# A change to a kernel

A Trainium2 kernel in raw Bass. Each change is traced through the code before it is run; then its result is given, and at the end why.

## The inputs

From the reference program:

~~~python
kernel_name = 'mk_macaron_d1_jaxref_r8_b9f0d4'
~~~

The reference program's inputs, by name, type and shape:

~~~text
L0_attn_x: float32 [4, 512, 128]
L0_attn_Wq: float32 [128, 128]
L0_attn_Wv: float32 [128, 128]
L0_attn_Wo: float32 [128, 128]
L0_attn_Wg: float32 [128, 128]
L0_attn_beta: float32 [16]
L0_attn_ln_gamma: float32 [128]
L0_attn_ln_beta: float32 [128]
L0_ffn_w_router: float32 [128, 8]
L0_ffn_w1: float32 [8, 128, 512]
L0_ffn_b1: float32 [8, 512]
L0_ffn_w2: float32 [8, 512, 128]
L0_ffn_b2: float32 [8, 128]
~~~

## The kernel

This version passes the check below.

~~~python
from contextlib import ExitStack
import concourse.bass as bass
from concourse import mybir
ALU = mybir.AluOpType
ACT = mybir.ActivationFunctionType
AX_X = mybir.AxisListType.X
F32 = mybir.dt.float32
F16 = mybir.dt.float16
I32 = mybir.dt.int32
P = 128
H = 128
T = 2048
NT = T // P
SEQ = 512
NG = T // SEQ
TG = SEQ // P
E = 8
F = 512
FC = F // P
NJ = NT + E - 1
RING = 6
W1C = F + FC
EPS = 1e-5
ROUTE_FIRST = False
WARM = [10, 16, 16, 4, 0, 2, 10]
W_SCALE = 4096.0
ROUND = 1.5 * 2.0 ** 23
C_ID, C_TRI, C_ONE, C_CENTER, C_IOTA, C_DEC, C_MASK, C_TOK = 0, 128, 256, 384, 512, 640, 648, 776
C_LANE = C_TOK + NT
C_ROUND = C_LANE + 1
C_SHARE = C_ROUND + 1 + E
C_END = C_SHARE + P
A_Q, A_V, A_G, A_O, A_GAMMA, A_BETA, A_DECAY, A_ROUTER = 0, 128, 256, 384, 512, 513, 514, 515
A_END = A_ROUTER + E
def program(nc, x, w1, w2, b2, attn, const, out):
    with ExitStack() as ctx:
        def sb(name, shape, dt=F32):
            return ctx.enter_context(nc.sbuf_tensor(name, shape, dt))
        def bank(name):
            return ctx.enter_context(nc.psum_tensor(name, [P, 512], F32))
        def sem(name):
            return ctx.enter_context(nc.semaphore(name))
        def sems(name, n):
            return [sem(f"{name}{i}") for i in range(n)]
        xn_dram = nc.dram_tensor("xn_rows", [T + P, H], F32, kind="Internal").ap()
        xn_rows = xn_dram[0:T, :].rearrange("(t p) h -> p t h", p=P)
        x_rows = x.rearrange("(t p) h -> p t h", p=P)
        out_rows = out.rearrange("(t p) h -> p t h", p=P)
        X = sb("X", [P, NT, H])
        XN = sb("XN", [P, NT, H])
        XT = sb("XT", [P, NG, SEQ])
        W1 = sb("W1", [P, E, W1C])
        W2 = sb("W2", [P, E, FC * H])
        B2 = sb("B2", [P, E, H])
        AW = sb("AW", [P, A_END])
        CST = sb("CST", [P, C_END])
        ident = CST[:, C_ID:C_ID + P]
        bns = sb("bns", [P, TG, 6])
        mv = sb("mv", [P, NT, 2])
        vare = sb("vare", [P, NT])
        rstd = sb("rstd", [P, NT])
        neg_half = sb("neg_half", [P, TG])
        nmr = sb("nmr", [P, NT])
        nmean = sb("nmean", [P, NT])
        router = sb("router", [P, E])
        logits = sb("logits", [P, NT, E])
        rmax = sb("rmax", [P, NT])
        z = sb("z", [P, NT, E])
        ez = sb("ez", [P, NT, E])
        ssum = sb("ssum", [P, NT])
        prob = sb("prob", [P, NT])
        half_w = sb("half_w", [P, NT])
        w_rest = sb("w_rest", [P, NT])
        w_parts = sb("w_parts", [P, NT, 3], F16)
        tile_w = sb("tile_w", [P, NT, 3, NJ], F16)
        w_sum = sb("w_sum", [P, NJ])
        w_of_slot = sb("w_of_slot", [P, NJ])
        key = sb("key", [P, NT, E])
        kmax = sb("kmax", [P, NT])
        oh = sb("oh", [P, E, NT])
        cnt = sb("cnt", [P, E])
        run = sb("run", [P, E, NT])
        part = sb("part", [P, 2 * E, NT])
        tiles = sb("tiles", [P, 1 + E])
        ends = sb("ends", [P, 1 + E])
        base = sb("base", [P, E])
        slot = sb("slot", [P, NT])
        slot_i = sb("slot_i", [P, NT], I32)
        lane_i = sb("lane_i", [P, NT], I32)
        tile_i = sb("tile_i", [P, NT], I32)
        idle = sb("idle", [P, 512], F16)
        lane_oh = sb("lane_oh", [P, NT, P], F16)
        tile_oh = sb("tile_oh", [P, NT, NJ], F16)
        tile_tok = sb("tile_tok", [P, NT, NJ], F16)
        unused = sb("unused", [P, NJ])
        row_of_slot = sb("row_of_slot", [P, NJ], I32)
        past = sb("past", [P, NJ, E])
        exp_f = sb("exp_f", [P, NJ])
        expert_of_tile = sb("expert_of_tile", [P, NJ], I32)
        xg = sb("xg", [P, RING, H])
        xgt = sb("xgt", [P, RING, P])
        w1c = sb("w1c", [P, RING, W1C])
        hid = sb("hid", [P, 2, F])
        yb = sb("yb", [P, 2, H])
        ys = sb("ys", [P, RING, H])
        decay_t = sb("decay_t", [P, 1])
        decay = sb("decay", [P, 1])
        decay_row = sb("decay_row", [P, SEQ])
        gb_half = sb("gb_half", [P, 2])
        state = sb("state", [P, 2, SEQ])
        yq = sb("yq", [P, 2, SEQ])
        th = sb("th", [P, 2, SEQ])
        gate2 = sb("gate2", [P, 2, SEQ])
        sq = sb("sq", [P, 2, SEQ])
        dg = sb("dg", [P, 2, SEQ])
        wo_gamma = sb("wo_gamma", [P, H])
        wo_beta = sb("wo_beta", [P, H])
        vary = sb("vary", [P, 2, TG])
        rstd_y = sb("rstd_y", [P, 2, TG])
        psT = [bank("psT0"), bank("psT1")]
        psH = [bank("psH0"), bank("psH1")]
        psY = [bank("psY0"), bank("psY1")]
        psR = bank("psR")
        psX = bank("psX")
        psV, psQ, psG, psD = psH[0], psH[1], psY[0], psY[1]
        def logit_bank(k, g):
            return (psH + psY)[g] if k == 0 else psT[g % 2]
        x_in = sems("x_in", NG)
        w1_in, w2_in, b2_in, aw_in, cst_in = sem("w1_in"), sem("w2_in"), sem("b2_in"), sem("aw_in"), sem("cst_in")
        order = sem("order")
        nh_set, idle_sb = sem("nh_set"), sem("idle_sb")
        var_sb, rstd_sb, xn_sb = sems("var_sb", 3), sems("rstd_sb", 3), sems("xn_sb", 3)
        xt_ps, xt_sb = sems("xt_ps", 3), sems("xt_sb", 3)
        logit_ps, z_sb, ez_sb, cnt_sb = sems("logit_ps", 2), sems("z_sb", 2), sems("ez_sb", 2), sems("cnt_sb", 2)
        pref_ps, hot_sb, row_ps, row_sb = sems("pref_ps", 2), sems("hot_sb", 2), sems("row_ps", 2), sems("row_sb", 2)
        exp_sb, xn_out = sems("exp_sb", 2), sems("xn_out", 2)
        logit_sb = sems("logit_sb", 2)
        pow_sb, spare_out, rw_ps, rw_sb = sem("pow_sb"), sem("spare_out"), sem("rw_ps"), sem("rw_sb")
        xg_in = [sems(f"xg_in{k}_", RING) for k in range(2)]
        y_out = [sems(f"y_out{k}_", RING) for k in range(2)]
        stream_out = sems("stream_out", 2)
        x_back = sems("x_back", NG)
        oht_sb, tok_sb = sems("oht_sb", 2), sems("tok_sb", 2)
        w_hot, w_ps, b_sb = sems("w_hot", 2), sems("w_ps", 2), sems("b_sb", 2)
        xg_ps, xg_sb, w1_sb, h_ps = sems("xg_ps", 2), sems("xg_sb", 2), sems("w1_sb", 2), sems("h_ps", 2)
        h_sb, y_ps, y_sb = sems("h_sb", 2), sems("y_ps", 2), sems("y_sb", 2)
        dt_sb = sem("dt_sb")
        v_ps, q_ps, g_ps, scan_sb, yq_sb = sem("v_ps"), sem("q_ps"), sem("g_ps"), sem("scan_sb"), sem("yq_sb")
        d_ps, th_sb, gate_sb, sq_sb, dg_sb = sem("d_ps"), sem("th_sb"), sem("gate_sb"), sem("sq_sb"), sem("dg_sb")
        beta_ps = sem("beta_ps")
        vy_ps, o_ps, vy_sb, ry_sb, x2_sb = sem("vy_ps"), sem("o_ps"), sem("vy_sb"), sem("ry_sb"), sem("x2_sb")
        def place(q, r):
            return q + r // RING, r % RING
        def ring_total(r):
            return 16 * len(range(r, NJ, RING))
        block = ctx.enter_context(nc.Block())
        @block.sync
        def _(sp):
            for g in range(NG):
                sp.dma_start(X[:, g * TG:(g + 1) * TG, :], x_rows[:, g * TG:(g + 1) * TG, :]).then_inc(x_in[g], 16)
                if g == 0:
                    sp.dma_start(CST[:, :], const).then_inc(cst_in, 16)
                    sp.dma_start(AW[:, :], attn).then_inc(aw_in, 16)
            sp.dma_start(W1[:, :, :].rearrange("p e n -> p (e n)"), w1).then_inc(w1_in, 16)
            sp.wait_ge(cst_in, 16)
            sp.dma_start(xn_dram[T:T + P, :], ident).then_inc(spare_out, 16)
            def store_xn(k, g):
                sp.wait_ge(xn_sb[2 * k], g + 1)
                sp.dma_start(xn_rows[:, g * TG:(g + 1) * TG, :],
                             XN[:, g * TG:(g + 1) * TG, :]).then_inc(xn_out[k], 16)
            def store_stream(k, g):
                sp.dma_start(out_rows[:, g * TG:(g + 1) * TG, :],
                             X[:, g * TG:(g + 1) * TG, :]).then_inc(stream_out[k], 16)
            for g in range(NG):
                store_xn(0, g)
                if g < NG - 1:
                    store_stream(0, g)
            sp.dma_start(W2[:, :, :].rearrange("p e n -> p (e n)"), w2).then_inc(w2_in, 16)
            sp.wait_ge(xg_in[0][1], 16)
            store_stream(0, NG - 1)
            sp.dma_start(B2[:, :, :].rearrange("p e n -> p (e n)"), b2.partition_broadcast(P)).then_inc(b2_in, 16)
            for r in range(RING):
                sp.wait_ge(y_out[0][r], ring_total(r))
            for g in range(NG):
                sp.dma_start(X[:, g * TG:(g + 1) * TG, :], out_rows[:, g * TG:(g + 1) * TG, :]).then_inc(x_back[g], 16)
            for g in range(NG):
                sp.wait_ge(x2_sb, g + 1)
                store_stream(1, g)
                store_xn(1, g)
            for r in range(RING):
                sp.wait_ge(y_out[1][r], ring_total(r))
        @block.gpsimd
        def _(pool):
            nc.gpsimd.memset(neg_half[:, :], -0.5).then_inc(nh_set, 1)
            pool.wait_ge(nh_set, 1)
            def rsqrt_x(n, g):
                c = slice(g * TG, (g + 1) * TG)
                pool.wait_ge(var_sb[n], g + 1)
                nc.gpsimd.tensor_tensor(rstd[:, c], vare[:, c], neg_half[:, :], ALU.pow).then_inc(pow_sb, 1)
                pool.wait_ge(pow_sb, n * NG + g + 1)
                nc.gpsimd.tensor_tensor(nmr[:, c], nmean[:, c], rstd[:, c], ALU.mult).then_inc(rstd_sb[n], 1)
            def rsqrt_y(b):
                pool.wait_ge(vy_sb, b + 1)
                nc.gpsimd.tensor_tensor(rstd_y[:, b % 2, :], vary[:, b % 2, :], neg_half[:, :],
                                        ALU.pow).then_inc(ry_sb, 1)
            def tile_tokens(k):
                pool.wait_ge(oht_sb[k], 1)
                nc.gpsimd.tensor_tensor(tile_tok[:, :, :], tile_oh[:, :, :],
                                        CST[:, C_TOK:C_TOK + NT].unsqueeze(2).broadcast_to([P, NT, NJ]),
                                        ALU.mult).then_inc(tok_sb[k], 1)
                for a in range(3):
                    last = nc.gpsimd.tensor_tensor(tile_w[:, :, a, :], tile_oh[:, :, :],
                                                   w_parts[:, :, a].unsqueeze(2).broadcast_to([P, NT, NJ]), ALU.mult)
                last.then_inc(w_hot[k], 1)
            def ffn(k):
                tile_tokens(k)
                pool.wait_ge(row_sb[k], 1)
                pool.wait_ge(xn_out[k], 16 * NG)
                def gather(j):
                    if j >= RING:
                        pool.wait_ge(xg_ps[k], j - RING + 1)
                    pool.indirect_dma_start(out=xg[:, j % RING, :], out_offset=None, in_=xn_dram,
                                            in_offset=bass.IndirectOffsetOnAxis(ap=row_of_slot[:, j:j + 1], axis=0)
                                            ).then_inc(xg_in[k][j % RING], 16)
                for j in range(RING):
                    gather(j)
                for j in range(NJ):
                    pool.wait_ge(y_sb[k], j + 1)
                    if j == 0:
                        pool.wait_ge(stream_out[k], 16 * NG)
                    pool.indirect_dma_start(out=out, in_=ys[:, j % RING, :], in_offset=None,
                                            out_offset=bass.IndirectOffsetOnAxis(ap=row_of_slot[:, j:j + 1], axis=0),
                                            bounds_check=T - 1, oob_is_err=False, compute_op=ALU.add
                                            ).then_inc(y_out[k][j % RING], 16)
                    if j + RING < NJ:
                        gather(j + RING)
            for g in range(NG):
                rsqrt_x(0, g)
            pool.wait_ge(spare_out, 16)
            ffn(0)
            for g in range(NG):
                rsqrt_x(1, g)
            for b in range(NG):
                rsqrt_y(b)
                rsqrt_x(2, b)
            ffn(1)
        @block.scalar
        def _(act):
            def evacuate(n, g):
                act.wait_ge(xt_ps[n], g + 1)
                nc.scalar.copy(XT[:, g, :], psT[g % 2][:, :]).then_inc(xt_sb[n], 1)
            def softmax_exp(k):
                act.wait_ge(z_sb[k], 1)
                nc.scalar.activation(ez[:, :, :], z[:, :, :], ACT.Exp).then_inc(ez_sb[k], 1)
            def normalise(n, g):
                act.wait_ge(rstd_sb[n], g + 1)
                for t in range(g * TG, (g + 1) * TG):
                    last = nc.scalar.activation(XN[:, t, :], X[:, t, :], ACT.Identity, scale=rstd[:, t:t + 1],
                                                bias=nmr[:, t:t + 1])
                last.then_inc(xn_sb[n], 1)
            def hidden(k, j, r):
                u = r % 2
                act.wait_ge(h_ps[k], j + 1)
                act.wait_ge(w1_sb[k], j + 1)
                for c in range(FC):
                    nc.scalar.activation(hid[:, u, c * P:(c + 1) * P], psH[u][:, c * P:(c + 1) * P], ACT.Relu,
                                         bias=w1c[:, r, F + c:F + c + 1]).then_inc(h_sb[k], 1)
            def ffn(k):
                with act.Fori(0, NJ // RING) as q:
                    for r in range(RING):
                        hidden(k, q * RING + r, r)
                for j in range(NJ - NJ % RING, NJ):
                    hidden(k, j, j % RING)
            def tanh_gate(b):
                act.wait_ge(g_ps, b + 1)
                nc.scalar.activation(th[:, b % 2, :], psG[:, :], ACT.Tanh, scale=0.5).then_inc(th_sb, 1)
            def square(b):
                act.wait_ge(d_ps, b + 1)
                nc.scalar.activation(sq[:, b % 2, :], psD[:, :], ACT.Square).then_inc(sq_sb, 1)
            act.wait_ge(aw_in, 16)
            nc.scalar.activation(decay_t[:, :], AW[:, A_DECAY:A_DECAY + 1], ACT.Tanh, scale=0.5).then_inc(dt_sb, 1)
            evacuate(0, 0)
            evacuate(0, 1)
            normalise(0, 0)
            evacuate(0, 2)
            evacuate(0, 3)
            for g in range(1, NG):
                normalise(0, g)
            softmax_exp(0)
            ffn(0)
            normalise(1, 0)
            evacuate(1, 0)
            normalise(1, 1)
            evacuate(1, 1)
            tanh_gate(0)
            square(0)
            normalise(1, 2)
            tanh_gate(1)
            evacuate(1, 2)
            normalise(1, 3)
            for b in range(NG):
                if b + 1 < NG:
                    square(b + 1)
                if b + 2 < NG:
                    tanh_gate(b + 2)
                evacuate(2, b)
                if b + 3 < NG:
                    evacuate(1, b + 3)
                normalise(2, b)
            softmax_exp(1)
            ffn(1)
        @block.tensor
        def _(pe):
            def keep_warm(n, bank_):
                for _ in range(n):
                    nc.tensor.matmul(bank_[:, :], idle[:, 0:P], idle[:, :], start=True, stop=True)
            def transpose_x(n, g, bank_read=None):
                pe.wait_ge(*((x_in[g], 16), (xn_sb[1], g + 1), (x2_sb, g + 1))[n])
                source = XN if n == 1 else X
                if bank_read:
                    pe.wait_ge(*bank_read)
                for i in range(TG):
                    last = nc.tensor.transpose(psT[g % 2][:, i * P:(i + 1) * P], source[:, g * TG + i, :], ident)
                last.then_inc(xt_ps[n], 1)
            def route(k, g):
                pe.wait_ge(xt_sb[2 * k], g + 1)
                for i in range(TG):
                    last = nc.tensor.matmul(logit_bank(k, g)[:, i * E:(i + 1) * E], XT[:, g, i * P:(i + 1) * P],
                                            router[:, :], start=True, stop=True)
                last.then_inc(logit_ps[k], 1)
            def slot_table(k):
                keep_warm(WARM[5], psR)
                pe.wait_ge(cnt_sb[k], 1)
                nc.tensor.matmul(psX[:, 0:E], CST[:, C_TRI:C_TRI + P], cnt[:, :], start=True, stop=True)
                nc.tensor.matmul(psX[:, E:2 * E], CST[:, C_SHARE:C_SHARE + P], cnt[:, :],
                                 start=True, stop=True).then_inc(pref_ps[k], 1)
                keep_warm(WARM[6], psR)
                pe.wait_ge(hot_sb[k], 1)
                pe.wait_ge(tok_sb[k], 1)
                for t in range(NT):
                    last = nc.tensor.matmul(psX[:, 2 * E:2 * E + NJ], lane_oh[:, t, :], tile_tok[:, t, :],
                                            start=(t == 0), stop=(t == NT - 1))
                last.then_inc(row_ps[k], 1)
            def slot_weights(k):
                pe.wait_ge(w_hot[k], 1)
                for t in range(NT):
                    last = nc.tensor.matmul(psR[:, 0:3 * NJ], lane_oh[:, t, :],
                                            tile_w[:, t, :, :].rearrange("p a j -> p (a j)"),
                                            start=(t == 0), stop=(t == NT - 1))
                last.then_inc(w_ps[k], 1)
            def turn(k, q, r):
                q, r = place(q, r)
                pe.wait_ge(xg_in[k][r], q * 16 + 16)
                nc.tensor.transpose(psT[r % 2][:, 0:P], xg[:, r, :], ident).then_inc(xg_ps[k], 1)
            def up(k, q, r):
                q, r = place(q, r)
                j, u = q * RING + r, r % 2
                pe.wait_ge(w1_sb[k], j + 1)
                pe.wait_ge(xg_sb[k], j + 1)
                for c in range(FC):
                    last = nc.tensor.matmul(psH[u][:, c * P:(c + 1) * P], w1c[:, r, c * P:(c + 1) * P],
                                            xgt[:, r, :], start=True, stop=True)
                last.then_inc(h_ps[k], 1)
            def down(k, q, r):
                j, u = q * RING + r, r % 2
                if not isinstance(j, int) or j >= 2:
                    pe.wait_ge(b_sb[k], j - 1)
                e = pe.value_load(expert_of_tile[0:1, bass.ds(j, 1)], min_val=0, max_val=E - 1)
                for c in range(FC):
                    pe.wait_ge(h_sb[k], j * FC + (c + 1))
                    last = nc.tensor.matmul(psY[u][:, 0:H], hid[:, u, c * P:(c + 1) * P],
                                            W2[:, bass.ds(e, 1), c * H:(c + 1) * H].rearrange("p e n -> p (e n)"),
                                            start=(c == 0), stop=(c == FC - 1))
                last.then_inc(y_ps[k], 1)
            def ffn(k):
                slot_weights(k)
                keep_warm(WARM[1], psH[0])
                pe.wait_ge(exp_sb[k], 1)
                turn(k, 0, 0)
                turn(k, 0, 1)
                up(k, 0, 0)
                def steady(q, r):
                    turn(k, q, r + 2)
                    up(k, q, r + 1)
                    if k == 0 and isinstance(q, int) and q + r == 0:
                        pe.wait_ge(w2_in, 16)
                    down(k, q, r)
                rounds = (NJ - 2) // RING
                for r in range(RING):
                    steady(0, r)
                with pe.Fori(1, rounds) as q:
                    for r in range(RING):
                        steady(q, r)
                for r in range(NJ - 2 - rounds * RING):
                    steady(rounds, r)
                q, r = divmod(NJ - 2, RING)
                up(k, q, r + 1)
                down(k, q, r)
                down(k, *place(q, r + 1))
            def project(b):
                pe.wait_ge(xt_sb[1], b + 1)
                for bank_, col, sem_, free in ((psV, A_V, v_ps, scan_sb), (psQ, A_Q, q_ps, yq_sb),
                                               (psG, A_G, g_ps, gate_sb)):
                    if b:
                        pe.wait_ge(free, b)
                    nc.tensor.matmul(bank_[:, :], AW[:, col:col + H], XT[:, b, :],
                                     start=True, stop=True).then_inc(sem_, 1)
            def centre(b):
                pe.wait_ge(yq_sb, b + 1)
                if b:
                    pe.wait_ge(dg_sb, b)
                nc.tensor.matmul(psD[:, :], CST[:, C_CENTER:C_CENTER + P], yq[:, b % 2, :],
                                 start=True, stop=True).then_inc(d_ps, 1)
            def token_variance(b):
                pe.wait_ge(sq_sb, b + 1)
                pe.wait_ge(xt_sb[1], min(b + 3, NG))
                if b >= 2:
                    pe.wait_ge(logit_sb[1], b - 1)
                for i in range(TG):
                    last = nc.tensor.matmul(psT[b % 2][:, i:i + 1], sq[:, b % 2, i * P:(i + 1) * P],
                                            CST[:, C_ONE:C_ONE + 1], start=True, stop=True)
                last.then_inc(vy_ps, 1)
            def out_beta(b):
                pe.wait_ge(gate_sb, b + 1)
                if b:
                    pe.wait_ge(x2_sb, b)
                for i in range(TG):
                    last = nc.tensor.matmul(psX[:, i * P:(i + 1) * P], gate2[:, b % 2, i * P:(i + 1) * P],
                                            wo_beta[:, :], start=True, stop=True)
                last.then_inc(beta_ps, 1)
            def out_gamma(b):
                pe.wait_ge(dg_sb, b + 1)
                for i in range(TG):
                    last = nc.tensor.matmul(psR[:, i * P:(i + 1) * P], dg[:, b % 2, i * P:(i + 1) * P],
                                            wo_gamma[:, :], start=True, stop=True)
                last.then_inc(o_ps, 1)
            pe.wait_ge(idle_sb, 1)
            keep_warm(WARM[0], psR)
            pe.wait_ge(cst_in, 16)
            pe.wait_ge(aw_in, 16)
            nc.tensor.matmul(psX[:, 0:E], CST[:, C_CENTER:C_CENTER + P], AW[:, A_ROUTER:A_ROUTER + E],
                             start=True, stop=True).then_inc(rw_ps, 1)
            transpose_x(0, 0)
            transpose_x(0, 1)
            pe.wait_ge(rw_sb, 1)
            for g in range(NG):
                route(0, g)
                if g + 2 < NG:
                    transpose_x(0, g + 2, (xt_sb[0], g + 1))
            slot_table(0)
            ffn(0)
            pe.wait_ge(x_back[0], 16)
            keep_warm(WARM[2], psR)
            transpose_x(1, 0)
            keep_warm(WARM[3], psR)
            project(0)
            transpose_x(1, 1)
            centre(0)
            project(1)
            out_beta(0)
            transpose_x(1, 2, (xt_sb[1], 1))
            token_variance(0)
            out_gamma(0)
            for b in range(NG):
                if b + 1 < NG:
                    centre(b + 1)
                if b + 2 < NG:
                    project(b + 2)
                transpose_x(2, b, (vy_sb, b + 1))
                if b + 3 < NG:
                    transpose_x(1, b + 3, (xt_sb[1], b + 2))
                if b + 1 < NG:
                    out_beta(b + 1)
                if ROUTE_FIRST or b + 1 == NG:
                    route(1, b)
                if b + 1 < NG:
                    token_variance(b + 1)
                    out_gamma(b + 1)
                    if not ROUTE_FIRST:
                        route(1, b)
            slot_table(1)
            ffn(1)
        @block.vector
        def _(dve):
            steps = [0]
            def mark(ins):
                steps[0] += 1
                ins.then_inc(order, 1)
                return steps[0]
            def step(ins):
                dve.wait_ge(order, mark(ins))
            def over(ap, n):
                return ap.unsqueeze(2).broadcast_to([ap.shape[0], ap.shape[1], n])
            def rows(ap, n):
                return ap.unsqueeze(1).broadcast_to([ap.shape[0], n, ap.shape[1]])
            v = nc.vector
            def ln_stats(n, g):
                for i in range(TG):
                    last = v.bn_stats(bns[:, i, :], X[:, g * TG + i, :])
                step(last)
                for i in range(TG):
                    last = v.bn_aggr(mv[:, g * TG + i, :], bns[:, i, :])
                step(last)
                v.tensor_scalar(nmean[:, g * TG:(g + 1) * TG], mv[:, g * TG:(g + 1) * TG, 0], -1.0, None, ALU.mult)
                v.tensor_scalar(vare[:, g * TG:(g + 1) * TG], mv[:, g * TG:(g + 1) * TG, 1], EPS, None,
                                ALU.add).then_inc(var_sb[n], 1)
            def keep_logits(k, g):
                dve.wait_ge(logit_ps[k], g + 1)
                dve.wait_ge(rstd_sb[2 * k], g + 1)
                c = slice(g * TG, (g + 1) * TG)
                v.tensor_tensor(logits[:, c, :], logit_bank(k, g)[:, 0:TG * E].rearrange("p (t e) -> p t e", e=E),
                                over(rstd[:, c], E), ALU.mult).then_inc(logit_sb[k], 1)
            def routing(k):
                dve.wait_ge(logit_sb[k], NG)
                step(v.tensor_reduce(rmax[:, :], logits[:, :, :], AX_X, ALU.max))
                v.tensor_tensor(z[:, :, :], logits[:, :, :], over(rmax[:, :], E), ALU.subtract).then_inc(z_sb[k], 1)
                dve.wait_ge(z_sb[k], 1)
                step(v.scalar_tensor_tensor(key[:, :, :], z[:, :, :], 0.0, rows(CST[:, C_DEC:C_DEC + E], NT),
                                            ALU.is_equal, ALU.mult))
                step(v.tensor_reduce(kmax[:, :], key[:, :, :], AX_X, ALU.max))
                step(v.tensor_tensor(oh[:, :, :].rearrange("p e t -> p t e"), key[:, :, :], over(kmax[:, :], E),
                                     ALU.is_equal))
                v.tensor_reduce(cnt[:, :], oh[:, :, :], AX_X, ALU.add).then_inc(cnt_sb[k], 1)
                counted = mark(v.tensor_tensor_scan(run[:, :, :].rearrange("p e t -> p (e t)"),
                                                    CST[:, C_MASK:C_MASK + NT * E],
                                                    oh[:, :, :].rearrange("p e t -> p (e t)"), 0.0, ALU.mult, ALU.add))
                dve.wait_ge(ez_sb[k], 1)
                summed = mark(v.tensor_reduce(ssum[:, :], ez[:, :, :], AX_X, ALU.add))
                dve.wait_ge(order, counted)
                v.tensor_tensor(part[:, 0:E, :], run[:, :, :], oh[:, :, :], ALU.mult)
                dve.wait_ge(order, summed)
                inverted = mark(v.reciprocal(prob[:, :], ssum[:, :]))
                dve.wait_ge(pref_ps[k], 1)
                rounded = mark(v.tensor_scalar(tiles[:, 1:1 + E], psX[:, E:2 * E], 0.5 - 0.5 / P, ROUND, ALU.add, ALU.add))
                dve.wait_ge(order, inverted)
                weighted = mark(v.tensor_scalar(half_w[:, :], prob[:, :], 0.5 * W_SCALE, None, ALU.mult))
                dve.wait_ge(order, rounded)
                added = mark(v.tensor_tensor_scan(ends[:, :], CST[:, C_ROUND:C_ROUND + 1 + E], tiles[:, :], 0.0,
                                                  ALU.add, ALU.add))
                dve.wait_ge(order, weighted)
                first = mark(v.tensor_copy(w_parts[:, :, 0], half_w[:, :]))
                dve.wait_ge(order, added)
                based = mark(v.scalar_tensor_tensor(base[:, :], ends[:, 0:E], float(P), psX[:, 0:E], ALU.mult, ALU.add))
                dve.wait_ge(order, first)
                rest = mark(v.tensor_tensor(w_rest[:, :], half_w[:, :], w_parts[:, :, 0], ALU.subtract))
                dve.wait_ge(order, based)
                placed = mark(v.tensor_tensor(part[:, E:2 * E, :], oh[:, :, :], over(base[:, :], NT), ALU.mult))
                dve.wait_ge(order, rest)
                second = mark(v.tensor_copy(w_parts[:, :, 1], w_rest[:, :]))
                dve.wait_ge(order, placed)
                slotted = mark(v.tensor_reduce(slot[:, :], part[:, :, :].rearrange("p e t -> p t e"), AX_X, ALU.add))
                dve.wait_ge(order, second)
                v.tensor_tensor(w_parts[:, :, 2], w_rest[:, :], w_parts[:, :, 1], ALU.subtract)
                dve.wait_ge(order, slotted)
                step(v.tensor_scalar(slot_i[:, :], slot[:, :], -1.0, None, ALU.add))
                v.tensor_scalar(tile_i[:, :], slot_i[:, :], 7, None, ALU.logical_shift_right)
                step(v.tensor_scalar(lane_i[:, :], slot_i[:, :], P - 1, None, ALU.bitwise_and))
                v.tensor_tensor(tile_oh[:, :, :], rows(CST[:, C_IOTA:C_IOTA + NJ], NT), over(tile_i[:, :], NJ),
                                ALU.is_equal).then_inc(oht_sb[k], 1)
                v.tensor_tensor(lane_oh[:, :, :], rows(CST[:, C_IOTA:C_IOTA + P], NT), over(lane_i[:, :], P),
                                ALU.is_equal).then_inc(hot_sb[k], 1)
                step(v.tensor_tensor(past[:, :, :], rows(ends[:, 1:1 + E], NJ), over(CST[:, C_IOTA:C_IOTA + NJ], E),
                                     ALU.is_le))
                step(v.tensor_reduce(exp_f[:, :], past[:, :, :], AX_X, ALU.add))
                v.tensor_scalar(expert_of_tile[:, :], exp_f[:, :], float(E - 1), None, ALU.min).then_inc(exp_sb[k], 1)
                dve.wait_ge(row_ps[k], 1)
                step(v.tensor_scalar(unused[:, :], psX[:, 2 * E:2 * E + NJ], 0.0, CST[:, C_LANE:C_LANE + 1],
                                     ALU.is_equal, ALU.mult))
                v.scalar_tensor_tensor(row_of_slot[:, :], psX[:, 2 * E:2 * E + NJ], float(T), unused[:, :],
                                       ALU.add, ALU.add).then_inc(row_sb[k], 1)
            def expert(j):
                return dve.value_load(expert_of_tile[0:1, bass.ds(j, 1)], min_val=0, max_val=E - 1)
            def fetch_w1(k, q, r):
                q, r = place(q, r)
                e = expert(q * RING + r)
                v.tensor_copy(w1c[:, r, :], W1[:, bass.ds(e, 1), :].rearrange("p e n -> p (e n)")
                              ).then_inc(w1_sb[k], 1)
            def fetch_x(k, q, r):
                q, r = place(q, r)
                dve.wait_ge(xg_ps[k], q * RING + (r + 1))
                v.tensor_copy(xgt[:, r, :], psT[r % 2][:, 0:P]).then_inc(xg_sb[k], 1)
            def finish(k, q, r):
                e = expert(q * RING + r)
                if not isinstance(q, int) or q:
                    dve.wait_ge(y_out[k][r], q * 16)
                elif k + r == 0:
                    dve.wait_ge(b2_in, 16)
                dve.wait_ge(y_ps[k], q * RING + (r + 1))
                v.tensor_tensor(yb[:, r % 2, :], psY[r % 2][:, 0:H],
                                B2[:, bass.ds(e, 1), :].rearrange("p e n -> p (e n)"), ALU.add).then_inc(b_sb[k], 1)
                dve.wait_ge(b_sb[k], q * RING + (r + 1))
                weight = w_of_slot[:, bass.ds(q * RING + r, 1)]
                v.tensor_tensor(ys[:, r, :], yb[:, r % 2, :], weight.broadcast_to([P, H]), ALU.mult).then_inc(y_sb[k], 1)
            def ffn(k):
                dve.wait_ge(exp_sb[k], 1)
                for r in range(3):
                    fetch_w1(k, 0, r)
                dve.wait_ge(w_ps[k], 1)
                step(v.tensor_reduce(w_sum[:, :], psR[:, 0:3 * NJ].rearrange("p (a j) -> p j a", a=3), AX_X, ALU.add))
                step(v.tensor_scalar(w_of_slot[:, :], w_sum[:, :], 1.0 / W_SCALE, None, ALU.mult))
                fetch_x(k, 0, 0)
                fetch_x(k, 0, 1)
                def steady(q, r):
                    fetch_x(k, q, r + 2)
                    s = q * RING + r
                    if not isinstance(s, int) or s > RING - 3:
                        dve.wait_ge(h_ps[k], s - (RING - 4))
                        dve.wait_ge(h_sb[k], FC * s - FC * (RING - 4))
                    fetch_w1(k, q, r + 3)
                    finish(k, q, r)
                rounds = (NJ - 3) // RING
                for r in range(RING):
                    steady(0, r)
                with dve.Fori(1, rounds) as q:
                    for r in range(RING):
                        steady(q, r)
                for r in range(NJ - 3 - rounds * RING):
                    steady(rounds, r)
                for s in range(NJ - 3, NJ):
                    if s + 2 < NJ:
                        fetch_x(k, *divmod(s + 2, RING))
                    finish(k, *divmod(s, RING))
            def stream_stats(b):
                dve.wait_ge(x_back[b], 16)
                ln_stats(1, b)
            def attend(b):
                u = b % 2
                dve.wait_ge(v_ps, b + 1)
                v.tensor_tensor_scan(state[:, u, :], decay_row[:, :], psV[:, :], 0.0,
                                     ALU.mult, ALU.add).then_inc(scan_sb, 1)
                dve.wait_ge(scan_sb, b + 1)
                dve.wait_ge(q_ps, b + 1)
                v.tensor_tensor(yq[:, u, :], psQ[:, :], state[:, u, :], ALU.mult).then_inc(yq_sb, 1)
                dve.wait_ge(th_sb, b + 1)
                v.scalar_tensor_tensor(gate2[:, u, :], th[:, u, :], 1.0, psG[:, :], ALU.add,
                                       ALU.mult).then_inc(gate_sb, 1)
            def gate(b):
                u = b % 2
                dve.wait_ge(gate_sb, b + 1)
                dve.wait_ge(d_ps, b + 1)
                dve.wait_ge(sq_sb, b + 1)
                v.tensor_tensor(dg[:, u, :], psD[:, :], gate2[:, u, :], ALU.mult).then_inc(dg_sb, 1)
            def var_y(b):
                dve.wait_ge(vy_ps, b + 1)
                v.tensor_scalar(vary[:, b % 2, :], psT[b % 2][:, 0:TG], 1.0 / H, EPS, ALU.mult,
                                ALU.add).then_inc(vy_sb, 1)
            def add_attention(b):
                dve.wait_ge(o_ps, b + 1)
                dve.wait_ge(beta_ps, b + 1)
                dve.wait_ge(ry_sb, b + 1)
                for i in range(TG):
                    t = b * TG + i
                    last = v.scalar_tensor_tensor(X[:, t, :], psR[:, i * P:(i + 1) * P], rstd_y[:, b % 2, i:i + 1],
                                                  X[:, t, :], ALU.mult, ALU.add)
                step(last)
                chunk = X[:, b * TG:(b + 1) * TG, :].rearrange("p t h -> p (t h)")
                v.tensor_tensor(chunk, chunk, psX[:, :], ALU.add).then_inc(x2_sb, 1)
                dve.wait_ge(x2_sb, b + 1)
                ln_stats(2, b)
            v.memset(idle[:, :], 0.0).then_inc(idle_sb, 1)
            v.memset(tiles[:, 0:1], ROUND)
            for g in range(NG):
                dve.wait_ge(x_in[g], 16)
                ln_stats(0, g)
                if g == 0:
                    dve.wait_ge(rw_ps, 1)
                    v.tensor_copy(router[:, :], psX[:, 0:E]).then_inc(rw_sb, 1)
            dve.wait_ge(cst_in, 16)
            for g in range(NG):
                keep_logits(0, g)
            routing(0)
            dve.wait_ge(w1_in, 16)
            ffn(0)
            dve.wait_ge(dt_sb, 1)
            v.tensor_scalar(decay[:, :], decay_t[:, :], 0.5, 0.5, ALU.mult, ALU.add)
            v.memset(decay_row[:, :], 1.0)
            step(v.tensor_scalar(gb_half[:, :], AW[:, A_GAMMA:A_GAMMA + 2], 0.5, None, ALU.mult))
            v.tensor_scalar(decay_row[:, :], decay_row[:, :], decay[:, 0:1], None, ALU.mult)
            v.tensor_scalar(wo_gamma[:, :], AW[:, A_O:A_O + H], gb_half[:, 0:1], None, ALU.mult)
            step(v.tensor_scalar(wo_beta[:, :], AW[:, A_O:A_O + H], gb_half[:, 1:2], None, ALU.mult))
            for g in range(NG):
                stream_stats(g)
            attend(0)
            gate(0)
            for b in range(NG):
                var_y(b)
                if b + 1 < NG:
                    attend(b + 1)
                add_attention(b)
                if b:
                    keep_logits(1, b - 1)
                if b + 1 < NG:
                    gate(b + 1)
            keep_logits(1, NG - 1)
            routing(1)
            ffn(1)
def kernel(**inputs):
    import numpy as np
    import concourse.bacc as bacc
    from concourse.bass_utils import run_bass_kernel_spmd
    a = {n: np.asarray(v) for n, v in inputs.items()}
    w1 = a["L0_ffn_w1"].transpose(1, 0, 2)
    b1 = a["L0_ffn_b1"].reshape(E, FC, P).transpose(2, 0, 1)
    w2 = a["L0_ffn_w2"].reshape(E, FC, P, H).transpose(2, 0, 1, 3)
    attn = np.concatenate([a["L0_attn_Wq"].T, a["L0_attn_Wv"].T, a["L0_attn_Wg"].T, a["L0_attn_Wo"].T,
                           a["L0_attn_ln_gamma"][:, None], a["L0_attn_ln_beta"][:, None],
                           np.repeat(a["L0_attn_beta"], H // a["L0_attn_beta"].shape[0])[:, None],
                           a["L0_ffn_w_router"]], axis=1)
    const = np.zeros((P, C_END), np.float32)
    const[:, C_ID:C_ID + P] = np.eye(P)
    const[:, C_TRI:C_TRI + P] = np.triu(np.ones((P, P)), 1)
    const[:, C_ONE:C_ONE + P] = 1.0
    const[:, C_CENTER:C_CENTER + P] = np.eye(P) - 1.0 / H
    const[:, C_IOTA:C_IOTA + P] = np.arange(P)
    const[:, C_DEC:C_DEC + E] = E - np.arange(E)
    const[:, C_MASK:C_MASK + NT * E] = np.tile(np.arange(NT) > 0, E)
    const[:, C_TOK:C_TOK + NT] = np.arange(P)[:, None] + P * np.arange(NT) - T
    const[:, C_LANE] = np.arange(P)
    const[:, C_ROUND:C_ROUND + 1 + E] = -ROUND
    const[:, C_SHARE:C_SHARE + P] = 1.0 / P
    arrays = {
        "x": np.ascontiguousarray(a["L0_attn_x"].reshape(T, H)),
        "w1": np.ascontiguousarray(np.concatenate([w1, b1], axis=2).reshape(P, E * W1C)),
        "w2": np.ascontiguousarray(w2.reshape(P, E * F)),
        "b2": np.ascontiguousarray(a["L0_ffn_b2"].reshape(E * H)),
        "attn": np.ascontiguousarray(attn),
        "const": const,
    }
    nc = bacc.Bacc("TRN2", target_bir_lowering=False, num_devices=1)
    args = [nc.dram_tensor(n, v.shape, mybir.dt.from_np(v.dtype), kind="ExternalInput").ap()
            for n, v in arrays.items()]
    out = nc.dram_tensor("out", (T, H), F32, kind="ExternalOutput").ap()
    program(nc, *args, out)
    r = run_bass_kernel_spmd(nc, [arrays], core_ids=[0])
    return r.results[0]["out"].reshape(a["L0_attn_x"].shape)
~~~

## The check

Each version is built for the chip and then run in the instruction-level simulator with its race detector on. The run must end, and the outputs must be finite and agree with the reference within bounds. A version can fail by a data race, a semaphore race, a deadlock, NaN or inf, wrong values, a read of memory that it has not written, or a refusal by the build. The simulator fills memory that was never written with NaN and refuses most reads of bytes that still belong to an earlier tile.

## Change 1, to the kernel above

~~~diff
--- before.py
+++ after.py
@@ -18,7 +18,7 @@
 F = 512
 FC = F // P
 NJ = NT + E - 1
-RING = 6
+RING = 8
 W1C = F + FC
 EPS = 1e-5
 ROUTE_FIRST = False
@@ -142,7 +142,7 @@
         x_back = sems("x_back", NG)
         oht_sb, tok_sb = sems("oht_sb", 2), sems("tok_sb", 2)
         w_hot, w_ps, b_sb = sems("w_hot", 2), sems("w_ps", 2), sems("b_sb", 2)
-        xg_ps, xg_sb, w1_sb, h_ps = sems("xg_ps", 2), sems("xg_sb", 2), sems("w1_sb", 2), sems("h_ps", 2)
+        xg_ps, xg_sb, h_ps = sems("xg_ps", 2), sems("xg_sb", 2), sems("h_ps", 2)
         h_sb, y_ps, y_sb = sems("h_sb", 2), sems("y_ps", 2), sems("y_sb", 2)
         dt_sb = sem("dt_sb")
         v_ps, q_ps, g_ps, scan_sb, yq_sb = sem("v_ps"), sem("q_ps"), sem("g_ps"), sem("scan_sb"), sem("yq_sb")
@@ -261,7 +261,6 @@
             def hidden(k, j, r):
                 u = r % 2
                 act.wait_ge(h_ps[k], j + 1)
-                act.wait_ge(w1_sb[k], j + 1)
                 for c in range(FC):
                     nc.scalar.activation(hid[:, u, c * P:(c + 1) * P], psH[u][:, c * P:(c + 1) * P], ACT.Relu,
                                          bias=w1c[:, r, F + c:F + c + 1]).then_inc(h_sb[k], 1)
@@ -355,7 +354,6 @@
             def up(k, q, r):
                 q, r = place(q, r)
                 j, u = q * RING + r, r % 2
-                pe.wait_ge(w1_sb[k], j + 1)
                 pe.wait_ge(xg_sb[k], j + 1)
                 for c in range(FC):
                     last = nc.tensor.matmul(psH[u][:, c * P:(c + 1) * P], w1c[:, r, c * P:(c + 1) * P],
@@ -363,8 +361,6 @@
                 last.then_inc(h_ps[k], 1)
             def down(k, q, r):
                 j, u = q * RING + r, r % 2
-                if not isinstance(j, int) or j >= 2:
-                    pe.wait_ge(b_sb[k], j - 1)
                 e = pe.value_load(expert_of_tile[0:1, bass.ds(j, 1)], min_val=0, max_val=E - 1)
                 for c in range(FC):
                     pe.wait_ge(h_sb[k], j * FC + (c + 1))
@@ -385,17 +381,18 @@
                     if k == 0 and isinstance(q, int) and q + r == 0:
                         pe.wait_ge(w2_in, 16)
                     down(k, q, r)
-                rounds = (NJ - 2) // RING
-                for r in range(RING):
-                    steady(0, r)
-                with pe.Fori(1, rounds) as q:
-                    for r in range(RING):
+                steady(0, 0)
+                steady(0, 1)
+                rounds = (NJ - 4) // RING
+                with pe.Fori(0, rounds) as q:
+                    for r in range(2, 2 + RING):
                         steady(q, r)
-                for r in range(NJ - 2 - rounds * RING):
-                    steady(rounds, r)
+                for j in range(2 + rounds * RING, NJ - 2):
+                    steady(*divmod(j, RING))
                 q, r = divmod(NJ - 2, RING)
                 up(k, q, r + 1)
                 down(k, q, r)
+                pe.wait_ge(b_sb[k], NJ - 2)
                 down(k, *place(q, r + 1))
             def project(b):
                 pe.wait_ge(xt_sb[1], b + 1)
@@ -573,15 +570,14 @@
             def fetch_w1(k, q, r):
                 q, r = place(q, r)
                 e = expert(q * RING + r)
-                v.tensor_copy(w1c[:, r, :], W1[:, bass.ds(e, 1), :].rearrange("p e n -> p (e n)")
-                              ).then_inc(w1_sb[k], 1)
+                v.tensor_copy(w1c[:, r, :], W1[:, bass.ds(e, 1), :].rearrange("p e n -> p (e n)"))
             def fetch_x(k, q, r):
                 q, r = place(q, r)
                 dve.wait_ge(xg_ps[k], q * RING + (r + 1))
                 v.tensor_copy(xgt[:, r, :], psT[r % 2][:, 0:P]).then_inc(xg_sb[k], 1)
             def finish(k, q, r):
                 e = expert(q * RING + r)
-                if not isinstance(q, int) or q:
+                if q:
                     dve.wait_ge(y_out[k][r], q * 16)
                 elif k + r == 0:
                     dve.wait_ge(b2_in, 16)
@@ -602,20 +598,10 @@
                 fetch_x(k, 0, 1)
                 def steady(q, r):
                     fetch_x(k, q, r + 2)
-                    s = q * RING + r
-                    if not isinstance(s, int) or s > RING - 3:
-                        dve.wait_ge(h_ps[k], s - (RING - 4))
-                        dve.wait_ge(h_sb[k], FC * s - FC * (RING - 4))
                     fetch_w1(k, q, r + 3)
                     finish(k, q, r)
-                rounds = (NJ - 3) // RING
-                for r in range(RING):
-                    steady(0, r)
-                with dve.Fori(1, rounds) as q:
-                    for r in range(RING):
-                        steady(q, r)
-                for r in range(NJ - 3 - rounds * RING):
-                    steady(rounds, r)
+                for j in range(NJ - 3):
+                    steady(*divmod(j, RING))
                 for s in range(NJ - 3, NJ):
                     if s + 2 < NJ:
                         fetch_x(k, *divmod(s + 2, RING))
~~~

### Trace

1. Hunks in order.
 - `RING` 6→8: `xg`, `xgt`, `w1c`, `ys` grow to 8 slots; `xg_in`, `y_out` grow to 8 semaphores per layer.
 - `w1_sb` is no longer created.
 - `hidden`: the `w1_sb` wait goes; it reads `w1c` bias columns.
 - `up`: the `w1_sb` wait goes; it reads `w1c`, `xgt` and writes `psH`.
 - `down`: the `b_sb >= j-1` wait goes; it writes `psY`.
 - PE `ffn`: two peeled trips, `Fori(0, rounds)` over r = 2..9, a remainder, and one `b_sb` wait before the last `down`.
 - `fetch_w1`: no increment.
 - `finish`: the test becomes `if q:`.
 - DVE `steady`: the `h_ps` and `h_sb` waits go, and the loop is fully unrolled.

2. Space. `NJ` = 16+8-1 = 23. `w1c` is 8·516·4 = 16512 B per partition; `xg`, `xgt` and `ys` are 4096 B each. Growth is 4128 + 3·1024 = 7200 B. The large tensors (X, XN, XT 24576; W1 16512; W2 16384; B2 4096; AW and CST 5812; rings 28800; attention buffers about 27.6 KB; hid and yb 5120; routing about 14 KB) come to roughly 143 KB, far below about 208 KiB. Semaphores total about 130 of the 256 on the core, of which some are reserved.

3. Loop coverage on PE. `steady(0,0)` and `steady(0,1)` do j = 0, 1. `rounds` = 19//8 = 2, so the loop does j = q·8+r for q = 0, 1 and r = 2..9, that is 2..17. The remainder is `range(18, 21)`: 18, 19, 20. The tail has `divmod(21, 8)` = (2,5): `up` 22, `down` 21, `down` 22. `turn` reaches 22 in steady(20). Every index occurs once.

4. Can r = 8 or 9 index out of range? `turn` and `up` call `place`, so r+2 = 11 becomes (q+1, 3), with wait (q+1)·16+16. `down` does not call `place`, but uses r only in j and in `u = r % 2`; 8 is even, so parity matches j. Nothing leaves the ring. The `w2_in` wait is still taken in `steady(0,0)`, the only call with int q and q+r = 0.

5. ACT: `Fori(0, 23//8)` covers 0..15, then `range(16, 23)` with `j % RING`. `ring_total(7)` = 16·len(range(7,23,8)) = 32, matching scatters 7 and 15; the other slots total 48.

6. Does `up(j)` see `w1c` written? DVE issues w1(0), w1(1), w1(2), then x(0), x(1); steady(s) issues x(s+2), w1(s+3), finish(s). For j = 3: w1(3) is in steady(0), x(3) in steady(1). For j = 22: w1(22) is in steady(19), x(22) in the s = 20 tail. So w1(j) always precedes x(j), whose copy increments `xg_sb`. Does the later increment cover the earlier write? The Trainium skill's PSUM page says the queue is strict FIFO, and its VectorE page says that the next op does not start until the pipe empties, but warns that the flush is not a data-visibility fence for an immediately following dependent read. Here the reader is on PE and waits on a completion increment from a later DVE instruction, with at least one full copy after w1(j). `nmean`, whose write has no increment and which GpSimd reads after `var_sb`, rests on the same relation. `pe.wait_ge(xg_sb[k], j + 1)` closes the read.

7. The ACT bias read follows: `h_ps >= j+1` is incremented by matmuls issued after that `xg_sb` wait. The order is transitive through PE.

8. Overwrite of `w1c`. steady(s) writes slot (s+3)%8, last used by j = s-5. First case s = 5: w1(8) over slot 0. Immediately before, `fetch_x` waits `xg_ps >= s+3`, meaning `turn(s+2)` completed. PE issued it in its steady(s), after `up(s)` and `down(s-1)`. The Trainium skill's TensorE page states that MATMULs start and complete in program order, so `up(s-5)` is finished. `down(s-1)` waited `h_sb >= (s-1)*4+4`, so ACT has done hidden(s-1) and, in order, hidden(s-5). For s = 5 the wait is xg_ps >= 8, after down(4), while only hidden(0) is needed. For s = 19 the same distance holds with hidden(14). The deleted `h_ps`/`h_sb` waits were implied.

9. LDWEIGHTS may be pulled ahead of in-flight matmuls. Could it read `w1c` before its wait? The `xg_sb` wait stands before the matmul pair in the queue, and weights of an earlier `up` were necessarily loaded before its matmul ended. This gives no early overwrite either.

10. Overwrite of `psY`. `down(j)` writes bank j%2, read by finish(j-2). Before it, `up(j+1)` waited `xg_sb >= j+2`, produced by x(j+1) in DVE steady(j-1), behind finish(j-2). For j = 2: xg_sb >= 4 means x(3), behind finish(0). For j = 20: x(21) in steady(19), behind finish(18). For j = 21: `up(22)` waits 23, x(22) stands behind finish(19). For j = 22 no further `up` exists; finish(20) makes `b_sb` 21, and `pe.wait_ge(b_sb[k], NJ - 2)` waits exactly 21.

11. `psT`: `turn(j+2)` follows `up(j)`, which waited `xg_sb >= j+1`, so x(j) has been read. `psH`: `up(j+1)` follows `down(j-1)`, which waited for all four of hidden(j-1). `hid`: hidden(j) waits `up(j)`, queued after `down(j-2)`. `xgt`: x(s+2) overwrites j = s-6, finished by the same `turn`.

12. `xg` and `ys`. gather(8) waits `xg_ps >= 1`; gather(22) waits 15, i.e. turn(14). Each slot semaphore therefore has one DMA in flight. finish(8) waits `y_out[k][0] >= 16`; finish(16) waits 32. In `finish` q is now always an int, so `if q:` decides correctly; q = 0, r = 0, k = 0 still waits `b2_in`.

13. Is there a cycle? turn(8) needs gather(8), which Pool issues after scatter 0, after `y_sb >= 1`, which needs down(0); PE reaches turn(8) only after down(5). The only scatter that DVE finish(8) waits for directly is scatter 0. The tail `b_sb >= 21` needs finish(20), which needs down(20), already issued. No cycle. SP waits `xg_in[0][1] >= 16` before the stream store that scatter 0 needs, and gather 1 precedes it on Pool.

14. Layer 1 reuse of `w1c` slots comes after attention, whose DVE waits depend on PE and ACT work issued after all of ffn(0). The unrolled DVE path uses `value_load` with int offsets, a form already used by peeled trips; each value lives briefly. The printed code does not show how the builder allocates them.

15. Every removed wait is implied by another chain, and no fault is found. The riskiest access is the `w1c` read without its own increment, closed by `pe.wait_ge(xg_sb[k], j + 1)`; next is the last `psY` write, closed by the `b_sb` wait at 21. The forecast is a pass.

Verdict before the run: it passes the check (chance of passing: 90 in 100).

### Result

The version passed the check.

## Why change 1 passed

A near version failed with a data race:

~~~text
PsumBankConflict: PSUM bank conflict (core 0): PE WRITE(psY0) and the earlier DVE READ(psY0) both use PSUM bank 4, partitions 0-31, and nothing orders them: the earlier instruction is DVE instruction #166 and engine PE is only synchronized with DVE instructions through #165.
Prior Instruction I-3270 : DVE TensorTensor out=[dt.float32@yb_set:[[256, 128], [1, 128]]] in=[dt.float32@psY0_set:[[512, 128], [1, 128]], dt.float32@B2_set:R[DVE_tmp_3275][[1024, 128], [1, 128]]] op=AluOpType.add  update:S[b_sb0]++1
[cut]
~~~

From that version to this one:

~~~diff
--- before.py
+++ after.py
@@ -19,5 +19,5 @@
 FC = F // P
 NJ = NT + E - 1
-RING = 6
+RING = 8
 W1C = F + FC
 EPS = 1e-5
@@ -393,4 +393,5 @@
                 up(k, q, r + 1)
                 down(k, q, r)
+                pe.wait_ge(b_sb[k], NJ - 2)
                 down(k, *place(q, r + 1))
             def project(b):
@@ -577,5 +578,5 @@
             def finish(k, q, r):
                 e = expert(q * RING + r)
-                if not isinstance(q, int) or q:
+                if q:
                     dve.wait_ge(y_out[k][r], q * 16)
                 elif k + r == 0:
@@ -600,12 +601,6 @@
                     fetch_w1(k, q, r + 3)
                     finish(k, q, r)
-                for r in range(RING):
-                    steady(0, r)
-                rounds = (NJ - 3) // RING
-                with dve.Fori(1, rounds) as q:
-                    for r in range(RING):
-                        steady(q, r)
-                for r in range(NJ - 3 - rounds * RING):
-                    steady(rounds, r)
+                for j in range(NJ - 3):
+                    steady(*divmod(j, RING))
                 for s in range(NJ - 3, NJ):
                     if s + 2 < NJ:
~~~

The easiest place to break is `psY`, because `down` lost its wait `pe.wait_ge(b_sb[k], j - 1)`. For j = 2 to 21 the order survives indirectly. `up(j+1)` stands before `down(j)` and waits `xg_sb >= j+2`. DVE issues that x copy behind `finish(j-2)`, which itself waits for its own `b_sb` increment.

The last trip has no later `up`. `up(22)` waits `xg_sb >= 23`, but in the tail x(22) is copied before `finish(20)`, so PE knows nothing of that `finish`'s add, which reads `psY0`. `down(22)` writes the same bank. `pe.wait_ge(b_sb[k], NJ - 2)` waits for 21, exactly the increment of `finish(20)`.

The near version lacks that line and was refused: PE WRITE(psY0) against a DVE read by a `TensorTensor` add that updates `b_sb0`, with PE synchronized only through #165 and the read being #166. The pair is likely `down(22)` and `finish(20)` of layer 0, since the message gives no j; #165 fits the x(22) copy. The rule, from the message and the Trainium skill's PSUM page, is that two engines on one bank and quadrant must be ordered. The kernel before the change had the wait in every `down` with j >= 2.

The `w1c` reads stay ordered because each w1(j) copy precedes the x(j) copy that `up` awaits through `xg_sb`.

The trace in hindsight. The forecast was right. Step 10 decided it: it followed the implied chain through j = 21, saw that j = 22 has no further `up`, and matched `b_sb` 21 to `finish(20)`. Steps 6 to 8 closed the other removed waits, for reading and overwriting `w1c`. The pass settles, for the simulator only, that a later DVE increment covers the `w1c` write and that the deleted `h_ps` and `h_sb` waits were implied. It also settles step 14's open point: the builder accepts the unrolled `value_load` calls. Whether the same holds on a chip was not run; the code's waits and in-order queues support it.

To carry over. When a per-trip bank-free wait is removed because another semaphore implies it, test the implication separately for the last trips of a software pipeline, where the instruction that carried it may no longer be issued or may stand before the read it should cover.
